# A change to a kernel

A Trainium2 kernel in raw Bass. Each change is traced through the code before it is run; then its result is given, and at the end why.

## The inputs

From the reference program:

~~~python
kernel_name = 'mk_macaron_d1_jaxref_r8_b13800'
_drawn_inputs = setup_inputs
def setup_inputs(seed: int=0):
    np.random.seed(seed)
    _w = jnp.asarray
    def _L0_attn_setup():
        import math
        import jax, jax.numpy as jnp
        import numpy as np
        HEADS = 16
        key = jax.random.key(seed)
        k1, k2, k3, k4, k5 = jax.random.split(key, 5)
        B, S, D = (2, 256, 128)
        return {'x': jax.random.normal(k1, (B, S, D), dtype=jnp.float32), 'Wqkv': jax.random.normal(k2, (3 * D, D), dtype=jnp.float32) * (1.0 / math.sqrt(D)), 'bqkv': jax.random.normal(k3, (3 * D,), dtype=jnp.float32) * 0.02, 'Wo': jax.random.normal(k4, (D, D), dtype=jnp.float32) * (1.0 / math.sqrt(D)), 'bo': jax.random.normal(k5, (D,), dtype=jnp.float32) * 0.02}
    _L0_attn_in = _L0_attn_setup()
    def _L0_ffn_setup():
        import jax, jax.numpy as jnp
        import numpy as np
        D_MODEL = 128
        D_MLP = 512
        N_EXPERTS = 8
        TOP_K = 2
        BATCH = 1
        POS = 256
        key = jax.random.key(seed)
        k0, k1, k2, k3, k4 = jax.random.split(key, 5)
        s = 0.02
        x = jax.random.normal(k0, (BATCH, POS, D_MODEL), jnp.float32)
        W_gate = jax.random.normal(k1, (D_MODEL, N_EXPERTS), jnp.float32) * s
        We_gate = jax.random.normal(k2, (N_EXPERTS, D_MODEL, D_MLP), jnp.float32) * s
        We_in = jax.random.normal(k3, (N_EXPERTS, D_MODEL, D_MLP), jnp.float32) * s
        We_out = jax.random.normal(k4, (N_EXPERTS, D_MLP, D_MODEL), jnp.float32) * s
        return {'x': x, 'W_gate': W_gate, 'We_gate': We_gate, 'We_in': We_in, 'We_out': We_out}
    _L0_ffn_in = _L0_ffn_setup()
    _d = {'L0_attn_x': _L0_attn_in['x'], 'L0_attn_Wqkv': _L0_attn_in['Wqkv'], 'L0_attn_bqkv': _L0_attn_in['bqkv'], 'L0_attn_Wo': _L0_attn_in['Wo'], 'L0_attn_bo': _L0_attn_in['bo'], 'L0_ffn_W_gate': _L0_ffn_in['W_gate'], 'L0_ffn_We_gate': _L0_ffn_in['We_gate'], 'L0_ffn_We_in': _L0_ffn_in['We_in'], 'L0_ffn_We_out': _L0_ffn_in['We_out']}
    _x0 = _d['L0_attn_x']
    _d['L0_attn_x'] = jax.random.normal(jax.random.fold_in(jax.random.key(seed), 1), (4, 512, 128), dtype=_x0.dtype)
    del _x0
    return _d
def setup_inputs(seed=0):
    import zlib
    import numpy as np
    out = dict(_drawn_inputs(seed))
    spreads = {}
    factors = {'L0_attn_bqkv': 5.671,
     'L0_attn_bo': 2.837,
     'L0_ffn_W_gate': 8.0,
     'L0_ffn_We_gate': 7.041,
     'L0_ffn_We_in': 7.02,
     'L0_ffn_We_out': 7.017}
    for name, (base, spread) in spreads.items():
        noise = np.random.default_rng([zlib.crc32(name.encode()), seed]).standard_normal(out[name].shape)
        drawn = base * np.exp(spread * noise) if base else spread * noise
        out[name] = jnp.asarray(drawn.astype(out[name].dtype))
    for name, factor in factors.items():
        out[name] = (out[name] * factor).astype(out[name].dtype)
    return out
~~~

## The kernel

This version passes the check below. Parts that the changes do not touch are left out, as marked.

~~~python
import concourse.bass as bass
from concourse import mybir
from contextlib import ExitStack
B, S, D = 4, 512, 128
HEADS, HD = 16, 8
F, E = 512, 8
P = 128
TILES = B * S // P
SLOTS = -(-(2 * TILES + E - 1) // 4) * 4
BLK = S // HEADS
NB = P // BLK
G = D // HD
GC = P // BLK
NC = G // GC
KROWS = 3 * HD
WE = 3072
EPS = 1e-5
def tile_no(it, c):
    return c if it is None else it * 4 + c
def half_no(it, c):
    return c // 2 if it is None else it * 2 + c // 2
def quarter_no(it, c):
    return c // 4 if it is None else it + c // 4
def wait(eng, sem, value):
    if isinstance(value, int) and value <= 0:
        return
    eng.wait_ge(sem, value)
def wait_apart(eng, sem, value, ready):
    value = value if isinstance(value, int) else eng.snap(value)
    eng.wait_ge(ready, 1)
    eng.wait_ge(sem, value)
def macaron_kernel(nc, x_in, w_gate_up, w_down, w_att, w_router, b_qk, b_v, b_o, out,
                   slot_x, slot_y, qk_hop, max_hop, att_hop):
    f32, f32r, bf16 = mybir.dt.float32, mybir.dt.float32r, mybir.dt.bfloat16
    i32, u32 = mybir.dt.int32, mybir.dt.uint32
    ALU = mybir.AluOpType
    ACT = mybir.ActivationFunctionType
    X = mybir.AxisListType.X
    ds = bass.ds
    ctx = ExitStack()
    with ctx:
        def sb(name, shape, dt=f32):
            return ctx.enter_context(nc.sbuf_tensor(name, shape, dt))
        def ps(name, shape):
            return ctx.enter_context(nc.psum_tensor(name, shape, f32))
        def sem(name):
            return ctx.enter_context(nc.semaphore(name))
# ... lines 48 to 64 left out
        thr = sb("thr", [P, TILES])
        slot_j = sb("slot_j", [1, SLOTS])
        before = sb("before", [P, E, E])
        halves = sb("halves", [P, 12])
# ... lines 69 to 71 left out
        rs = sb("rs", [P, TILES, 4])
        lgB = sb("lgB", [P, 4, E])
        lg = sb("lg", [P, TILES, E])
        r1 = sb("r1", [P, TILES, E])
        r2 = sb("r2", [P, TILES, E])
        one1 = sb("one1", [P, TILES, E])
        one2 = sb("one2", [P, TILES, E])
        sel = sb("sel", [P, TILES, E], bf16)
        m1 = sb("m1", [P, TILES])
        m2 = sb("m2", [P, TILES])
# ... lines 82 to 89 left out
        mm = sb("mm", [P, E, E])
        se = sb("se", [1, SLOTS, E])
        sef = sb("sef", [1, SLOTS])
        slot_w = sb("slot_w", [1, SLOTS], i32)
        posf = sb("posf", [P, TILES, 2])
        pos = sb("pos", [P, TILES, 2], u32)
        wts = sb("wts", [P, TILES, 2])
        pos_now = sb("pos_now", [P, 2, 2], u32)
        yg = sb("yg", [P, 2, 2, D])
        xn_t = sb("xn_t", [P, 2, D])
# ... lines 100 to 110 left out
        oA = sb("oA", [P, P])
        yB = sb("yB", [P, D])
        stage = big[:, 0:4 * 1536].rearrange("p (r c) -> p r c", r=4)
        zeros = big[:, 6144:8192]
        xg = big[:, 0:512].rearrange("p (r c) -> p r c", r=4)
        s_act = big[:, 512:1536].rearrange("p (r c) -> p r c", r=2)
        h_act = big[:, 1536:2560].rearrange("p (r c) -> p r c", r=2)
        y_out = big[:, 2560:2816].rearrange("p (r c) -> p r c", r=2)
        prob = big[:, :].rearrange("p (a b c s) -> p a b c s", a=2, b=NB, c=2)
        hT_h = stack[:, 0:1024].rearrange("p (r c) -> p r c", r=2)
        hT_l = stack[:, 1024:2048].rearrange("p (r c) -> p r c", r=2)
        xg_h = xT_split[:, 0:256].rearrange("p (r c) -> p r c", r=2)
        xg_l = xT_split[:, 256:512].rearrange("p (r c) -> p r c", r=2)
        xr_h = xT_split[:, 512:1024]
        xr_l = xT_split[:, 1024:1536]
        def q_st(r, rows=KROWS + 1):
            return stack[32 * r:32 * r + rows, 0:2048].rearrange("p (b s) -> p b s", b=NB)
        def k_st(r, rows=KROWS + 1):
            return stack[32 * r:32 * r + rows, 2048:4096].rearrange("p (b s) -> p b s", b=NB)
        S0 = ps("S0", [P, 512])
        S1 = ps("S1", [P, 512])
        ST0 = ps("ST0", [P, 1024])
        ST1 = ps("ST1", [P, 1024])
        PVB = ps("PVB", [P, 512])
        MISC = ps("MISC", [P, 512])
        SB = [S0, S1]
        ST = [ST0, ST1]
        gate_p = [S0[:, :], S1[:, :]]
        up_p = [ST0[:, 0:512], ST0[:, 512:1024]]
        hT_p = [ST1[:, 0:512], ST1[:, 512:1024]]
        xg_p = PVB[:, 0:P]
        y_p = MISC[:, 0:2 * D]
        x_loaded, small_loaded, w_raw = sem("x_loaded"), sem("small_loaded"), [sem(f"w_raw{i}") for i in range(4)]
        zero_ready, zeroed = sem("zero_ready"), sem("zeroed")
        const_ready, pool_step = sem("const_ready"), sem("pool_step")
        w_hi_done, w_lo_done = sem("w_hi_done"), sem("w_lo_done")
        small_hi, small_done = sem("small_hi"), sem("small_done")
        dve_step = sem("dve_step")
        class Phase:
            def __init__(self, f):
                for name in ("stats", "rstd", "xn", "xT", "xhi", "xlo", "logit", "lgB", "lg", "gap", "exp2",
                             "sel", "rank", "pos", "slotw", "sent",
                             "xgT", "xgh", "xgl", "gate", "up", "silu", "h", "hT", "hTh", "hTl", "outp", "yB", "y", "half"):
                    self.__dict__[name] = sem(f"{name}_{f}")
                self.xg = [sem(f"xg{r}_{f}") for r in range(4)]
                self.stored = [sem(f"stored{r}_{f}") for r in range(2)]
                self.gathered = [sem(f"gathered{r}_{f}") for r in range(2)]
                self.combined = sem(f"combined_{f}")
                self.pos_now = sem(f"pos_now_{f}")
        ffn = [Phase(0), Phase(1)]
        a_stats, a_rstd, a_xn, a_xT, a_xah, a_xaf, a_xal = map(sem, (
            "a_stats", "a_rstd", "a_xn", "a_xT", "a_xah", "a_xaf", "a_xal"))
        a_qkv, a_qkh, a_qkl, a_v = map(sem, ("a_qkv", "a_qkh", "a_qkl", "a_v"))
        a_hop = sem("a_hop")
        a_stacked = [sem(f"a_stacked{r}") for r in range(4)]
        a_s, a_max = sem("a_s"), sem("a_max")
        a_mT, a_negm, a_mhop = sem("a_mT"), sem("a_negm"), sem("a_mhop")
        a_mrow = [sem(f"a_mrow{r}") for r in range(4)]
        a_st, a_exp, a_pv, a_o = sem("a_st"), sem("a_exp"), sem("a_pv"), sem("a_o")
        a_ohop, a_nd = sem("a_ohop"), sem("a_nd")
        a_vals, a_vh, a_vl, a_op, a_oB, a_oA, a_x = map(sem, (
            "a_vals", "a_vh", "a_vl", "a_op", "a_oB", "a_oA", "a_x"))
        stored_out = sem("stored_out")
        a_pool_step, a_ob, a_bn, a_rec = map(sem, ("a_pool_step", "a_ob", "a_bn", "a_rec"))
        class Steps:
            def __init__(self, eng, s):
                self.eng, self.s, self.n = eng, s, 0
            def link(self, ins):
                self.n += 1
                ins.then_inc(self.s, 1)
                self.eng.wait_ge(self.s, self.n)
        def sync_program(sp):
            sp.dma_start(x_sb[:, :, :], x_in.rearrange("(n p) d -> p n d", p=P)).then_inc(x_loaded, 16)
            sp.dma_start(w_small[:, :], w_att).then_inc(small_loaded, 16)
            sp.dma_start(bqk_sb[:, :], b_qk).then_inc(small_loaded, 16)
            sp.dma_start(bv_sb[:, :], b_v).then_inc(small_loaded, 16)
            sp.dma_start(bo_sb[:, :], b_o).then_inc(small_loaded, 16)
            with sp.Fori(0, E // 4) as it:
                for r in range(4):
                    sp.wait_ge(w_lo_done, it * 4)
                    sp.dma_start(stage[:, r, 0:1024].rearrange("p (k f) -> p k f", k=2),
                                 w_gate_up[ds(it * 4 + r, 1)].rearrange("e k p f -> p (e k) f")).then_inc(w_raw[r], 16)
                    sp.dma_start(stage[:, r, 1024:1536].rearrange("p (c d) -> p c d", c=4),
                                 w_down[ds(it * 4 + r, 1)].rearrange("e (c p) d -> p (e c) d", p=P)).then_inc(w_raw[r], 16)
            sp.wait_ge(zero_ready, 1)
            for a in range(0, SLOTS, 8):
                sp.dma_start(slot_x[a * P:(a + 8) * P, :].rearrange("(n p) d -> p n d", p=P),
                             zeros[:, 0:1024].rearrange("p (n d) -> p n d", d=D)).then_inc(zeroed, 16)
            slots_sp(sp, 0)
            attention_sp(sp)
            slots_sp(sp, 1)
            q = ffn[1]
            with sp.Fori(0, TILES // 4) as it:
                sp.wait_ge(q.combined, it * 4 + 4)
                sp.dma_start(out.rearrange("(n p) d -> p n d", p=P)[:, ds(it * 4, 4), :],
                             x_sb[:, ds(it * 4, 4), :]).then_inc(stored_out, 16)
            sp.wait_ge(stored_out, 16 * (TILES // 4))
        def slots_sp(sp, f):
            q = ffn[f]
            def load(it, c):
                j, r = tile_no(it, c), c % 4
                wait(sp, q.xgT, j - 3 if not isinstance(j, int) or j >= 4 else 0)
                sp.dma_start(xg[:, r, :], slot_x[ds(j * P, P), :]).then_inc(q.xg[r], 16)
            def store(it, c):
                j, r = tile_no(it, c), c % 2
                sp.wait_ge(q.y, j + 1)
                sp.dma_start(slot_y[ds(j * P, P), :], y_out[:, r, :]).then_inc(q.stored[r], 16)
            sp.wait_ge(q.sent, 16 * 2 * TILES)
            if f == 0:
                sp.wait_ge(w_lo_done, E)
            else:
                sp.wait_ge(a_pv, 2 * TILES)
            for c in range(4):
                load(None, c)
            with sp.Fori(0, SLOTS // 4 - 1) as it:
                for c in range(4):
                    load(it, c + 4)
                    store(it, c)
            for c in range(4):
                store(None, SLOTS - 4 + c)
            if f == 0:
                pass
        def attention_sp(sp):
            def stack_in(it, c):
                n, r = tile_no(it, c), c % 4
                sp.wait_ge(a_qkl, n + 1)
                sp.dma_start(qk_hop.rearrange("a p t -> p a t"),
                             qk_hl[:, :, :, :].rearrange("p h k (b t) -> p (h k b) t", t=BLK).bitcast(f32))\
                    .then_inc(a_hop, 16)
                sp.wait_ge(a_hop, n * 16 + 16)
                wait(sp, a_st, n * 8 - 24 if not isinstance(n, int) or n >= 4 else 0)
                src = qk_hop.rearrange("(h k b) (d g) t -> h k d b (g t)", h=2, k=2, d=HD)
                for part, (qs, ks) in enumerate(((0, 0), (1, 0), (0, 1))):
                    for dst, k, s in ((q_st, 0, qs), (k_st, 1, ks)):
                        sp.dma_start(stack_rows(dst, r, part).bitcast(f32), src[s, k]).then_inc(a_stacked[r], 16)
            def stack_rows(which, r, part):
                base = 0 if which is q_st else 2048
                return stack[32 * r + part * HD:32 * r + (part + 1) * HD, base:base + 2048].rearrange(
                    "p (b s) -> p b s", b=NB)
            def max_in(it, c):
                n, r = tile_no(it, c), c % 4
                sp.wait_ge(a_negm, n + 1)
                sp.dma_start(max_hop, neg_m[:, :].bitcast(f32)).then_inc(a_mhop, 16)
                sp.wait_ge(a_mhop, n * 16 + 16)
                row = stack[32 * r + KROWS:32 * r + KROWS + 1, 0:2048]
                sp.dma_start(row.bitcast(f32), max_hop.rearrange("(o a) s -> o (a s)", o=1)).then_inc(a_mrow[r], 16)
            def out_hop(it, c):
                n = tile_no(it, c)
                sp.wait_ge(a_o, n + 1)
                sp.dma_start(att_hop, o_sb[:, :]).then_inc(a_ohop, 16)
                sp.wait_ge(a_ohop, n * 16 + 16)
                wait(sp, a_vals, n)
                src = att_hop.rearrange("(b k d) (g t) -> k (d g) b t", b=NB, k=4, g=G)
                for k in range(2):
                    sp.dma_start(nd[:, k, :].rearrange("p (b t) -> p b t", b=NB), src[k]).then_inc(a_nd, 16)
            def turn(it, c, i=None):
                i = c if it is None else None
                ok = lambda n: it is not None or 0 <= n < TILES
                if ok(c - 1):
                    out_hop(it, c - 1)
                if ok(c + 1):
                    max_in(it, c + 1)
                if ok(c + 3):
                    stack_in(it, c + 3)
            for_turns(sp, turn)
        def for_turns(eng, turn):
            for c in range(-3, 1):
                turn(None, c)
            with eng.Fori(0, 3) as it:
                for c in range(1, 5):
                    turn(it, c)
            for c in range(13, 17):
                turn(None, c)
        def gpsimd_program(pool):
            st = Steps(pool, pool_step)
# ... lines 286 to 301 left out
            pool.iota(thr[:, :], pattern=[[P, TILES]], base=0, channel_multiplier=0,
                      allow_small_or_imprecise_dtypes=True)
            pool.iota(slot_j[:, :], pattern=[[1, SLOTS]], base=0, channel_multiplier=0,
                      allow_small_or_imprecise_dtypes=True).then_inc(const_ready, 1)
            pool.wait_ge(const_ready, 1)
            for f in range(2):
                route_pool(pool, st, f)
                if f == 0:
                    pool.wait_ge(zeroed, 16 * (SLOTS // 8))
                scatter_pool(pool, f)
                if f == 0:
                    attention_pool(pool, st)
            q = ffn[1]
            for r in range(2):
                pool.wait_ge(q.stored[r], 16 * SLOTS // 2)
            for c in range(2):
                gather(pool, 1, c, 1, c)
# ... lines 319 to 321 left out
        def rstd_chain(pool, link, m, r):
            c = [halves[:, k * 4:k * 4 + m.shape[1]] for k in range(3)]
            link(pool.tensor_tensor(out=r[:, :, 1], in0=m[:, :, 1], in1=c[2], op=ALU.add))
            link(pool.tensor_tensor(out=r[:, :, 0], in0=r[:, :, 1], in1=c[0], op=ALU.pow))
            link(pool.tensor_tensor(out=r[:, :, 2], in0=r[:, :, 0], in1=r[:, :, 0], op=ALU.mult))
            link(pool.tensor_tensor(out=r[:, :, 2], in0=r[:, :, 2], in1=r[:, :, 1], op=ALU.mult))
            link(pool.tensor_tensor(out=r[:, :, 2], in0=r[:, :, 2], in1=c[0], op=ALU.mult))
            link(pool.tensor_tensor(out=r[:, :, 2], in0=r[:, :, 2], in1=c[1], op=ALU.add))
            return pool.tensor_tensor(out=r[:, :, 3], in0=r[:, :, 2], in1=r[:, :, 0], op=ALU.mult)
        def route_pool(pool, st, f):
            q = ffn[f]
            for i in range(TILES // 4):
                pool.wait_ge(q.stats, i + 1)
                rstd_chain(pool, st.link, mv[:, 4 * i:4 * i + 4, :], rs[:, 4 * i:4 * i + 4, :]).then_inc(q.rstd, 1)
        def scatter_pool(pool, f):
            q = ffn[f]
            pool.wait_ge(q.pos, 1)
            for n in range(TILES):
                for k in range(2):
                    pool.indirect_dma_start(slot_x, bass.IndirectOffsetOnAxis(ap=pos[:, n, k:k + 1], axis=0),
                                            xn_all[:, n, :], None).then_inc(q.sent, 16)
        def gather(pool, f, n, turn_no, r):
            q = ffn[f]
            wait(pool, q.combined, n - 1)
            pool.tensor_copy(out=pos_now[:, r, :], in_=pos[:, ds(n, 1), :].rearrange("p a k -> p (a k)"))\
                .then_inc(q.pos_now, 1)
            pool.wait_ge(q.pos_now, n + 1)
            pool.tensor_tensor(out=carrier[:, :], in0=halves[:, 0:1], in1=halves[:, 0:1], op=ALU.add)
            for k in range(2):
                pool.indirect_dma_start(yg[:, r, k, :], None, slot_y,
                                        bass.IndirectOffsetOnAxis(ap=pos_now[:, r, k:k + 1], axis=0))\
                    .then_inc(q.gathered[r], 16)
        def attention_pool(pool, st):
            q = ffn[0]
            for r in range(2):
                pool.wait_ge(q.stored[r], 16 * SLOTS // 2)
            def rest(it, c):
                n = tile_no(it, c)
                pool.wait_ge(a_stats, n + 1)
                steps = [0]
                def link(ins):
                    steps[0] += 1
                    ins.then_inc(a_pool_step, 1)
                    pool.wait_ge(a_pool_step, n * 6 + steps[0])
                rstd_chain(pool, link, mv[:, 0:1, :], rs[:, 0:1, :]).then_inc(a_rstd, 1)
            def residual(it, c):
                n = tile_no(it, c)
                pool.wait_ge(a_oA, n + 1)
                xt = x_sb[:, ds(n, 1), :].rearrange("p a d -> p (a d)")
                pool.tensor_tensor(out=oA[:, :], in0=oA[:, :], in1=bo_sb[:, :], op=ALU.add).then_inc(a_ob, 1)
                pool.wait_ge(a_ob, n + 1)
                pool.tensor_tensor(out=xt, in0=xt, in1=oA[:, :], op=ALU.add).then_inc(a_x, 1)
            def turn(it, c):
                ok = lambda n: it is not None or 0 <= n < TILES
                if ok(c + 3):
                    gather(pool, 0, tile_no(it, c + 3), half_no(it, c + 3) + 1, (c + 3) % 2)
                    rest(it, c + 3)
                if ok(c - 1):
                    residual(it, c - 1)
            for_turns(pool, turn)
        def scalar_program(act):
# ... lines 383 to 386 left out
            for f in range(2):
                route_act(act, f)
                if f == 0:
                    with act.Fori(0, E // 4) as it:
                        for r in range(4):
                            act.wait_ge(w_raw[r], it * 32 + 32)
                            we = w_exp[:, ds(it * 4 + r, 1), :].rearrange("p a c -> p (a c)")
                            act.activation(we[:, 0:2048].rearrange("p (k h f) -> p k h f", k=2, h=2)[:, :, 0, :],
                                           stage[:, r, 0:1024].rearrange("p (k f) -> p k f", k=2), ACT.Copy)
                            act.activation(we[:, 2048:3072].rearrange("p (c h d) -> p c h d", c=4, h=2)[:, :, 0, :],
                                           stage[:, r, 1024:1536].rearrange("p (c d) -> p c d", c=4), ACT.Copy).then_inc(w_hi_done, 1)
                slots_act(act, f)
                if f == 0:
                    attention_act(act)
        def route_act(act, f):
            q = ffn[f]
            for i in range(TILES // 4):
                act.wait_ge(q.xT, i + 1)
                wait(act, q.logit, i)
                act.activation(xr_h, S0[:, :], ACT.Copy).then_inc(q.xhi, 1)
                act.wait_ge(q.logit, i + 1)
                wait(act, q.lg, i)
                act.activation(lgB[:, :, :], S1[:, 0:64].rearrange("p (k h e) -> p k h e", k=4, h=2)[:, :, 1, :],
                               ACT.Copy).then_inc(q.lgB, 1)
            act.wait_ge(q.gap, 1)
            act.activation(e2[:, :], e2[:, :], ACT.Exp).then_inc(q.exp2, 1)
        def slots_act(act, f):
            q = ffn[f]
            def turn(it, c):
                ok = lambda n: it is not None or 0 <= n < SLOTS
                j = tile_no(it, c)
                if ok(c + 1):
                    act.wait_ge(q.xgT, j + 2)
                    wait(act, q.up, j)
                    act.activation(xg_h[:, (c + 1) % 2, :], xg_p, ACT.Copy).then_inc(q.xgh, 1)
                if ok(c):
                    act.wait_ge(q.gate, j + 1)
                    wait(act, q.h, j - 1)
                    act.activation(s_act[:, c % 2, :], gate_p[c % 2], ACT.Silu).then_inc(q.silu, 1)
                if ok(c - 1):
                    act.wait_ge(q.hT, j)
                    wait(act, q.outp, j - 2)
                    act.activation(hT_h[:, (c - 1) % 2, :], hT_p[(c - 1) % 2], ACT.Copy).then_inc(q.hTh, 1)
                if ok(c - 2):
                    act.wait_ge(q.outp, j - 1)
                    wait(act, q.y, j - 2)
                    act.activation(yB[:, :], y_p[:, D:2 * D], ACT.Copy).then_inc(q.yB, 1)
            slot_turns(act, turn)
        def slot_turns(eng, turn):
            for c in range(-1, 2):
                turn(None, c)
            with eng.Fori(0, SLOTS // 4 - 1) as it:
                for c in range(2, 6):
                    turn(it, c)
            for c in range(SLOTS - 2, SLOTS + 2):
                turn(None, c)
        def attention_act(act):
            def exps(it, c, k):
                n, cp, b = tile_no(it, c), k // NB, k % NB
                act.wait_ge(a_st, n * 8 + k + 1)
                wait(act, a_pv, n * 2 + cp - 1)
                act.activation(prob[:, cp, b, :, :].rearrange("p c s -> p (c s)"), ST[k % 2][:, :], ACT.Exp,
                               scale=HD ** -0.5).then_inc(a_exp, 1)
            def negm(it, c):
                n = tile_no(it, c)
                act.wait_ge(a_mT, n + 1)
                wait(act, a_mhop, n * 16)
                act.activation(neg_m[:, :], MISC[0:NB * NC, 0:P], ACT.Copy, scale=-1.0).then_inc(a_negm, 1)
            def xa_evac(it, c):
                n = tile_no(it, c)
                act.wait_ge(a_xT, n + 1)
                wait(act, a_qkv, n)
                act.activation(xa_f[:, :], MISC[:, 0:P], ACT.Copy).then_inc(a_xaf, 1)
                act.activation(xa[:, 0, :], MISC[:, 0:P], ACT.Copy).then_inc(a_xah, 1)
            def qk_evac(it, c):
                n = tile_no(it, c)
                act.wait_ge(a_qkv, n + 1)
                wait(act, a_hop, n * 16)
                for k in range(2):
                    ins = act.activation(qk_hl[:, 0, k, :], MISC[:, P * (k + 1):P * (k + 2)], ACT.Identity,
                                         bias=bqk_sb[:, k:k + 1])
                ins.then_inc(a_qkh, 1)
            def o_evac(it, c):
                n = tile_no(it, c)
                act.wait_ge(a_pv, n * 2 + 2)
                wait(act, a_ohop, n * 16)
                act.activation(o_sb[:, :], PVB[:, :], ACT.Copy).then_inc(a_o, 1)
            def vals_hi(it, c):
                n = tile_no(it, c)
                act.wait_ge(a_vals, n + 1)
                wait(act, a_op, n)
                act.activation(vh[:, 0, :], vals[:, :], ACT.Copy).then_inc(a_vh, 1)
            def op_evac(it, c):
                n = tile_no(it, c)
                act.wait_ge(a_op, n + 1)
                wait(act, a_oA, n)
                act.activation(oB[:, :], MISC[:, P:2 * P], ACT.Copy).then_inc(a_oB, 1)
            def turn(it, c):
                ok = lambda n: it is not None or 0 <= n < TILES
                for k in range(8):
                    if ok(c):
                        exps(it, c, k)
                    if k == 1 and ok(c + 1):
                        negm(it, c + 1)
                    if k == 2 and ok(c - 1):
                        o_evac(it, c - 1)
                    if k == 3 and ok(c + 3):
                        xa_evac(it, c + 3)
                    if k == 5 and ok(c + 3):
                        qk_evac(it, c + 3)
                if ok(c - 1):
                    vals_hi(it, c - 1)
                    op_evac(it, c - 1)
            for_turns(act, turn)
        def vector_program(dve):
            st = Steps(dve, dve_step)
            dve.wait_ge(const_ready, 1)
            for f in range(2):
# ... lines 505 to 513 left out
                if f == 0:
                    with dve.Fori(0, E // 4) as it:
                        for r in range(4):
                            dve.wait_ge(w_hi_done, it * 4 + r + 1)
                            we = w_exp[:, ds(it * 4 + r, 1), :].rearrange("p a c -> p (a c)")
                            gu = we[:, 0:2048].rearrange("p (k h f) -> p k h f", k=2, h=2)
                            dn = we[:, 2048:3072].rearrange("p (c h d) -> p c h d", c=4, h=2)
                            dve.tensor_tensor(gu[:, :, 1, :], stage[:, r, 0:1024].rearrange("p (k f) -> p k f", k=2),
                                              gu[:, :, 0, :].bitcast(f32), ALU.subtract)
                            dve.tensor_tensor(dn[:, :, 1, :], stage[:, r, 1024:1536].rearrange("p (c d) -> p c d", c=4),
                                              dn[:, :, 0, :].bitcast(f32), ALU.subtract).then_inc(w_lo_done, 1)
                slots_dve(dve, f)
                if f == 0:
                    attention_dve(dve)
            q = ffn[1]
            with dve.Fori(0, TILES // 2) as it:
                for c in range(2):
                    combine(dve, 1, it * 2 + c, it + 1, c)
        def combine(dve, f, n, turn_no, r):
            q = ffn[f]
            dve.wait_ge(q.gathered[r], turn_no * 32)
            xt = x_sb[:, ds(n, 1), :].rearrange("p a d -> p (a d)")
            w = wts[:, ds(n, 1), :].rearrange("p a k -> p (a k)")
            dve.scalar_tensor_tensor(out=xt, in0=yg[:, r, 0, :], scalar=w[:, 0:1], in1=xt, op0=ALU.mult, op1=ALU.add)\
                .then_inc(q.half, 1)
            dve.wait_ge(q.half, n + 1)
            dve.scalar_tensor_tensor(out=xt, in0=yg[:, r, 1, :], scalar=w[:, 1:2], in1=xt, op0=ALU.mult, op1=ALU.add)\
                .then_inc(q.combined, 1)
        def norm_dve(dve, st, f):
            q = ffn[f]
# ... lines 544 to 547 left out
            for i in range(TILES // 4):
# ... lines 549 to 551 left out
                for k in range(4):
                    ins = dve.bn_aggr(mv[:, 4 * i + k, :], st6[:, 4 * i + k, :])
                ins.then_inc(q.stats, 1)
            for i in range(TILES // 4):
                dve.wait_ge(q.rstd, i + 1)
                for k in range(4):
                    n = 4 * i + k
                    ins = dve.tensor_scalar(out=xn_all[:, n, :], in0=x_sb[:, n, :], scalar1=mv[:, n, 0:1],
                                            scalar2=rs[:, n, 3:4], op0=ALU.subtract, op1=ALU.mult)
                ins.then_inc(q.xn, 1)
        def route_dve(dve, st, f):
            q = ffn[f]
            link = st.link
            for i in range(TILES // 4):
                dve.wait_ge(q.xhi, i + 1)
                dve.tensor_tensor(xr_l, S0[:, :], xr_h.bitcast(f32), ALU.subtract).then_inc(q.xlo, 1)
                dve.wait_ge(q.lgB, i + 1)
                ins = dve.tensor_tensor(lg[:, 4 * i:4 * i + 4, :],
                                        S1[:, 0:64].rearrange("p (k h e) -> p k h e", k=4, h=2)[:, :, 0, :],
                                        lgB[:, :, :], ALU.add)
                ins.then_inc(q.lg, 1)
            dve.wait_ge(q.lg, TILES // 4)
            te = [P, TILES, E]
            wide = lambda a: a.unsqueeze(2).to_broadcast(te)
            rev_b = rev[:, :].unsqueeze(1).to_broadcast(te)
            def first_of_max(logits, m, one):
                link(dve.tensor_reduce(m[:, :], logits, X, ALU.max))
                link(dve.tensor_tensor(r1[:, :, :], logits, wide(m[:, :]), ALU.is_equal))
                link(dve.tensor_tensor(r1[:, :, :], r1[:, :, :], rev_b, ALU.mult))
                link(dve.tensor_reduce(kk[:, :], r1[:, :, :], X, ALU.max))
                link(dve.tensor_tensor(one[:, :, :], r1[:, :, :], wide(kk[:, :]), ALU.is_equal))
            first_of_max(lg[:, :, :], m1, one1)
            link(dve.scalar_tensor_tensor(out=r2[:, :, :], in0=one1[:, :, :], scalar=-3e38, in1=lg[:, :, :],
                                          op0=ALU.mult, op1=ALU.add))
            first_of_max(r2[:, :, :], m2, one2)
            dve.tensor_tensor(e2[:, :], m2[:, :], m1[:, :], ALU.subtract).then_inc(q.gap, 1)
            dve.tensor_tensor(sel[:, :, :], one1[:, :, :], one2[:, :, :], ALU.add).then_inc(q.sel, 1)
            dve.wait_ge(q.exp2, 1)
            link(dve.tensor_scalar(out=kk[:, :], in0=e2[:, :], scalar1=1.0, scalar2=2.0, op0=ALU.add, op1=ALU.mult))
            link(dve.reciprocal(wts[:, :, 0], kk[:, :]))
            link(dve.tensor_tensor(wts[:, :, 1], wts[:, :, 0], e2[:, :], ALU.mult))
            dve.wait_ge(q.rank, 1)
            link(dve.tensor_copy(n_e[:, :], MISC[:, 128:128 + E]))
            link(dve.tensor_tensor(cmp[:, :, :], thr[:, :].unsqueeze(1).to_broadcast([P, E, TILES]),
                                   n_e[:, :].unsqueeze(2).to_broadcast([P, E, TILES]), ALU.is_lt))
            link(dve.tensor_reduce(sl_e[:, :], cmp[:, :, :], X, ALU.add))
            link(dve.tensor_tensor(mm[:, :, :], before[:, :, :], sl_e[:, :].unsqueeze(1).to_broadcast([P, E, E]), ALU.mult))
            link(dve.tensor_reduce(off[:, :], mm[:, :, :], X, ALU.add))
            dve.tensor_tensor(incl[:, :], off[:, :], sl_e[:, :], ALU.add)
            link(dve.tensor_scalar(out=offs[:, :], in0=off[:, :], scalar1=float(P), scalar2=None, op0=ALU.mult))
            link(dve.tensor_tensor(r1[:, :, :], MISC[:, 0:P].rearrange("p (n e) -> p n e", e=E),
                                   offs[:, :].unsqueeze(1).to_broadcast(te), ALU.add))
            dve.tensor_tensor(r2[:, :, :], r1[:, :, :], one1[:, :, :], ALU.mult)
            link(dve.tensor_tensor(r1[:, :, :], r1[:, :, :], one2[:, :, :], ALU.mult))
            dve.tensor_reduce(posf[:, :, 0], r2[:, :, :], X, ALU.add)
            link(dve.tensor_reduce(posf[:, :, 1], r1[:, :, :], X, ALU.add))
            dve.tensor_copy(pos[:, :, :], posf[:, :, :]).then_inc(q.pos, 1)
            link(dve.tensor_tensor(se[:, :, :], incl[0:1, :].unsqueeze(1).to_broadcast([1, SLOTS, E]),
                                   slot_j[:, :].unsqueeze(2).to_broadcast([1, SLOTS, E]), ALU.is_le))
            link(dve.tensor_reduce(sef[:, :], se[:, :, :], X, ALU.add))
            link(dve.tensor_scalar(out=sef[:, :], in0=sef[:, :], scalar1=float(E - 1), scalar2=float(WE),
                                   op0=ALU.min, op1=ALU.mult))
            dve.tensor_copy(slot_w[:, :], sef[:, :]).then_inc(q.slotw, 1)
        def slots_dve(dve, f):
            q = ffn[f]
            def turn(it, c):
                ok = lambda n: it is not None or 0 <= n < SLOTS
                j = tile_no(it, c)
                if ok(c + 1):
                    dve.wait_ge(q.xgh, j + 2)
                    dve.tensor_tensor(xg_l[:, (c + 1) % 2, :], xg_p, xg_h[:, (c + 1) % 2, :].bitcast(f32),
                                      ALU.subtract).then_inc(q.xgl, 1)
                if ok(c):
                    dve.wait_ge(q.silu, j + 1)
                    dve.wait_ge(q.up, j + 1)
                    wait(dve, q.hT, j - 1)
                    dve.tensor_tensor(h_act[:, c % 2, :], up_p[c % 2], s_act[:, c % 2, :], ALU.mult).then_inc(q.h, 1)
                if ok(c - 1):
                    dve.wait_ge(q.hTh, j)
                    dve.tensor_tensor(hT_l[:, (c - 1) % 2, :], hT_p[(c - 1) % 2], hT_h[:, (c - 1) % 2, :].bitcast(f32),
                                      ALU.subtract).then_inc(q.hTl, 1)
                if ok(c - 2):
                    dve.wait_ge(q.yB, j - 1)
                    if it is not None:
                        dve.wait_ge(q.stored[c % 2], half_no(it, c - 2) * 16)
                    elif c - 2 >= 2:
                        dve.wait_ge(q.stored[c % 2], (c - 2) // 2 * 16)
                    dve.tensor_tensor(y_out[:, c % 2, :], y_p[:, 0:D], yB[:, :], ALU.add).then_inc(q.y, 1)
            slot_turns(dve, turn)
        def attention_dve(dve):
            def norm(it, c):
                n = tile_no(it, c)
                combine(dve, 0, n, half_no(it, c) + 1, c % 2)
                wait_apart(dve, ffn[0].combined, n + 1, const_ready)
                dve.bn_stats(st6[:, 0, :], x_sb[:, ds(n, 1), :].rearrange("p a d -> p (a d)")).then_inc(a_bn, 1)
                wait_apart(dve, a_bn, n + 1, const_ready)
                dve.bn_aggr(mv[:, 0, :], st6[:, 0, :]).then_inc(a_stats, 1)
            def xn(it, c):
                n = tile_no(it, c)
                dve.wait_ge(a_rstd, n + 1)
                dve.tensor_scalar(out=xn_t[:, c % 2, :], in0=x_sb[:, ds(n, 1), :].rearrange("p a d -> p (a d)"),
                                  scalar1=mv[:, 0, 0:1], scalar2=rs[:, 0, 3:4], op0=ALU.subtract, op1=ALU.mult)\
                    .then_inc(a_xn, 1)
            def xa_lo(it, c):
                n = tile_no(it, c)
                dve.wait_ge(a_xah, n + 1)
                dve.tensor_tensor(xa[:, 1, :], xa_f[:, :], xa[:, 0, :].bitcast(f32), ALU.subtract).then_inc(a_xal, 1)
            def qk_lo(it, c):
                n = tile_no(it, c)
                dve.wait_ge(a_qkh, n + 1)
                for k in range(2):
                    ins = dve.scalar_tensor_tensor(out=qk_hl[:, 1, k, :], in0=MISC[:, P * (k + 1):P * (k + 2)],
                                                   scalar=bqk_sb[:, k:k + 1], in1=qk_hl[:, 0, k, :].bitcast(f32),
                                                   op0=ALU.add, op1=ALU.subtract)
                ins.then_inc(a_qkl, 1)
                dve.tensor_tensor(v_st[:, c % 4, :, :, 0:HD],
                                  MISC[:, 3 * P:4 * P].rearrange("p (b c d) -> p b c d", b=NB, c=NC),
                                  bv_sb[:, :].rearrange("p (c d) -> p c d", c=NC).unsqueeze(1).to_broadcast([P, NB, NC, HD]),
                                  ALU.add).then_inc(a_v, 1)
            def row_max(it, c, u):
                n = tile_no(it, c)
                dve.wait_ge(a_s, n * 16 + u + 1)
                dve.tensor_reduce(mx[:, c % 2, u:u + 1], SB[u % 2][:, :], X, ALU.max).then_inc(a_max, 1)
            def normalise(it, c):
                n = tile_no(it, c)
                dve.wait_ge(a_nd, n * 32 + 32)
                dve.reciprocal(nd[:, 1, :], nd[:, 1, :]).then_inc(a_rec, 1)
                dve.wait_ge(a_rec, n + 1)
                dve.tensor_tensor(vals[:, :], nd[:, 0, :], nd[:, 1, :], ALU.mult).then_inc(a_vals, 1)
                dve.wait_ge(a_vh, n + 1)
                dve.tensor_tensor(vh[:, 1, :], vals[:, :], vh[:, 0, :].bitcast(f32), ALU.subtract).then_inc(a_vl, 1)
            def project(it, c):
                n = tile_no(it, c)
                dve.wait_ge(a_oB, n + 1)
                wait(dve, a_x, n)
                dve.tensor_tensor(oA[:, :], MISC[:, 0:P], oB[:, :], ALU.add).then_inc(a_oA, 1)
            def turn(it, c):
                ok = lambda n: it is not None or 0 <= n < TILES
                if ok(c + 3):
                    norm(it, c + 3)
                for u in range(16):
                    if ok(c + 2):
                        row_max(it, c + 2, u)
                    if u == 3 and ok(c + 3):
                        xn(it, c + 3)
                    if u == 7 and ok(c + 3):
                        xa_lo(it, c + 3)
                    if u == 11 and ok(c + 3):
                        qk_lo(it, c + 3)
                if ok(c - 1):
                    normalise(it, c - 1)
                    project(it, c - 1)
            for_turns(dve, turn)
        def tensor_program(pe):
            pe.wait_ge(const_ready, 1)
            for f in range(2):
                route_pe(pe, f)
                slots_pe(pe, f)
                if f == 0:
                    attention_pe(pe)
        def route_pe(pe, f):
            q = ffn[f]
            for i in range(TILES // 4):
                pe.wait_ge(q.xn, i + 1)
                wait(pe, q.xlo, i)
                for k in range(4):
                    ins = pe.transpose(S0[:, P * k:P * (k + 1)], xn_all[:, 4 * i + k, :], ident[:, :])
                ins.then_inc(q.xT, 1)
                pe.wait_ge(q.xlo, i + 1)
                if i == 0 and f == 0:
                    pe.wait_ge(small_done, 1)
                wait(pe, q.lg, i)
                for k in range(4):
                    pe.matmul(S1[:, 16 * k:16 * k + 16], xr_h[:, P * k:P * (k + 1)], w_r[:, :], start=True, stop=False)
                    ins = pe.matmul(S1[:, 16 * k:16 * k + 16], xr_l[:, P * k:P * (k + 1)], w_r[:, :], start=False, stop=True)
                ins.then_inc(q.logit, 1)
            pe.wait_ge(q.sel, 1)
            flat = sel[:, :, :].rearrange("p n e -> p (n e)")
            pe.matmul(MISC[:, 0:P], upper[:, :], flat, start=True, stop=False)
            for s in range(1, TILES):
                pe.matmul(MISC[:, E * s:P], ones_b[:, :], flat[:, 0:P - E * s], start=False, stop=(s == TILES - 1))
            for n in range(TILES):
                ins = pe.matmul(MISC[:, P:P + E], ones_b[:, :], flat[:, E * n:E * n + E], start=(n == 0), stop=(n == TILES - 1))
            ins.then_inc(q.rank, 1)
        def slots_pe(pe, f):
            q = ffn[f]
            pe.wait_ge(q.slotw, 1)
            pe.wait_ge(w_lo_done, E)
            flat = w_exp[:, :, :].rearrange("p e c -> p (e c)")
            def turn(it, c):
                ok = lambda n: it is not None or 0 <= n < SLOTS
                j = tile_no(it, c)
                if ok(c):
                    w_up = pe.value_load(slot_w[0:1, ds(j, 1)], min_val=0, max_val=WE * (E - 1))
                if ok(c - 2):
                    w_down = pe.value_load(slot_w[0:1, ds(j - 2, 1)], min_val=0, max_val=WE * (E - 1))
                if ok(c):
                    wait(pe, q.xgl, j + 1)
                if ok(c + 1):
                    pe.wait_ge(q.xg[(c + 1) % 4], quarter_no(it, c + 1) * 16 + 16)
                    pe.transpose(xg_p, xg[:, (c + 1) % 4, :], ident[:, :]).then_inc(q.xgT, 1)
                if ok(c):
                    xh, xl = xg_h[:, c % 2, :], xg_l[:, c % 2, :]
                    for dst, free, done, base in ((gate_p[c % 2], q.silu, q.gate, 0), (up_p[c % 2], q.h, q.up, 1024)):
                        wait(pe, free, j - 1)
                        pe.matmul(dst, xh, flat[:, ds(w_up + base, F)], start=True, stop=False)
                        pe.matmul(dst, xh, flat[:, ds(w_up + (base + F), F)], start=False, stop=False)
                        pe.matmul(dst, xl, flat[:, ds(w_up + base, F)], start=False, stop=True).then_inc(done, 1)
                if ok(c - 1):
                    pe.wait_ge(q.h, j)
                    wait(pe, q.hTl, j - 2)
                    r = (c - 1) % 2
                    for k in range(4):
                        ins = pe.transpose(hT_p[r][:, P * k:P * (k + 1)], h_act[:, r, P * k:P * (k + 1)], ident[:, :])
                    ins.then_inc(q.hT, 1)
                if ok(c - 2):
                    pe.wait_ge(q.hTl, j - 1)
                    wait(pe, q.y, j - 2)
                    r = c % 2
                    for k in range(4):
                        for part, src in enumerate((hT_h, hT_l)):
                            ins = pe.matmul(y_p, src[:, r, P * k:P * (k + 1)], flat[:, ds(w_down + (2048 + 256 * k), 2 * D)],
                                            start=(k == 0 and part == 0), stop=(k == 3 and part == 1))
                    ins.then_inc(q.outp, 1)
            slot_turns(pe, turn)
        def attention_pe(pe):
            def cols(t, b, c=None):
                t = t[:, b, :]
                return t if c is None else t[:, P * c:P * (c + 1)]
            def scores_for_max(it, c, u):
                n, r = tile_no(it, c), c % 4
                b, ch = u // NC, u % NC
                if u == 0:
                    pe.wait_ge(a_stacked[r], quarter_no(it, c) * 96 + 96)
                wait(pe, a_max, n * 16 + u - 1)
                pe.matmul(SB[u % 2][:, :], cols(q_st(r, KROWS), b, ch), cols(k_st(r, KROWS), b),
                          start=True, stop=True).then_inc(a_s, 1)
            def scores(it, c, k):
                n, r = tile_no(it, c), c % 4
                cp, b = k // NB, k % NB
                if k == 0:
                    pe.wait_ge(a_mrow[r], quarter_no(it, c) * 16 + 16)
                wait(pe, a_exp, n * 8 + k - 1)
                for cc in range(2):
                    ins = pe.matmul(ST[k % 2][:, 512 * cc:512 * (cc + 1)], cols(k_st(r), b, 2 * cp + cc), cols(q_st(r), b),
                                    start=True, stop=True)
                ins.then_inc(a_st, 1)
            def values(it, c, cp):
                n = tile_no(it, c)
                pe.wait_ge(a_exp, n * 8 + 4 * cp + 4)
                if cp == 0:
                    pe.wait_ge(a_v, n + 1)
                    wait(pe, a_o, n)
                for cc in range(2):
                    for b in range(NB):
                        ins = pe.matmul(PVB[32 * b:32 * b + 32, :], v_st[:, c % 4, b, 2 * cp + cc, :], prob[:, cp, b, cc, :],
                                        start=(cp == 0 and cc == 0), stop=(cp == 1 and cc == 1))
                ins.then_inc(a_pv, 1)
            def max_t(it, c):
                n = tile_no(it, c)
                pe.wait_ge(a_max, n * 16 + 16)
                pe.transpose(MISC[0:NB * NC, 0:P], mx[:, c % 2, :], ident[:, :]).then_inc(a_mT, 1)
            def x_t(it, c, after_m):
                n = tile_no(it, c)
                pe.wait_ge(a_xn, n + 1)
                if after_m:
                    pe.wait_ge(a_negm, n - 1)
                pe.transpose(MISC[:, 0:P], xn_t[:, c % 2, :], ident[:, :]).then_inc(a_xT, 1)
# ... lines 820 to 833 left out
            def project(it, c):
                n = tile_no(it, c)
                pe.wait_ge(a_vl, n + 1)
                pe.matmul(MISC[:, 0:2 * P], vh[:, 0, :], w_o[:, :], start=True, stop=False)
                pe.matmul(MISC[:, 0:2 * P], vh[:, 1, :], w_o[:, :], start=False, stop=True).then_inc(a_op, 1)
            def turn(it, c):
                ok = lambda n: it is not None or 0 <= n < TILES
                n = tile_no(it, c)
                for k in range(8):
                    if ok(c):
                        scores(it, c, k)
                    if ok(c + 2):
                        scores_for_max(it, c + 2, 2 * k)
                        scores_for_max(it, c + 2, 2 * k + 1)
                    if k == 1 and ok(c - 1):
                        values(it, c - 1, 1)
                    if k == 1 and ok(c + 1):
                        if ok(c - 2) and (it is not None and c >= 2 or it is None):
                            pe.wait_ge(a_oA, n - 1)
                        elif it is not None:
                            pe.wait_ge(a_oA, n - 1)
                        wait(pe, a_v, n + 3 if ok(c + 2) else TILES)
                        max_t(it, c + 1)
                    if k == 2 and ok(c + 3):
                        if c + 3 > 0 or it is not None:
                            wait(pe, a_v, n + 3)
                        x_t(it, c + 3, ok(c + 1))
                    if k == 4 and ok(c + 3):
                        qkv(it, c + 3)
                    if k == 5 and ok(c):
                        values(it, c, 0)
                if ok(c - 1):
                    if ok(c + 3):
                        pe.wait_ge(a_v, n + 4)
                    elif ok(c + 1):
                        pe.wait_ge(a_negm, n + 2)
                    project(it, c - 1)
# ... lines 871 to 877 left out
_OUT_SHAPE = (B, S, D)
def kernel(**inputs):
# ... lines 880 to 901 left out
    aps = {k: nc.dram_tensor(k, v.shape, f32, kind="ExternalInput").ap() for k, v in arrays.items()}
    out = nc.dram_tensor("out", (B * S, D), f32, kind="ExternalOutput").ap()
    scratch = [nc.dram_tensor(n, s, f32, kind="Internal").ap() for n, s in (
# ... lines 905 to 911 left out
~~~

## The check

Each version is built for the chip and then run in the instruction-level simulator with its race detector on. The run must end, and the outputs must be finite and agree with the reference within bounds. A version can fail by a data race, a semaphore race, a deadlock, NaN or inf, wrong values, a read of memory that it has not written, or a refusal by the build. The simulator fills memory that was never written with NaN and refuses most reads of bytes that still belong to an earlier tile.

## Change 1, to the kernel above

~~~diff
--- before.py
+++ after.py
@@ -148,15 +148,25 @@
         dve_step = sem("dve_step")
         class Phase:
             def __init__(self, f):
-                for name in ("stats", "rstd", "xn", "xT", "xhi", "xlo", "logit", "lgB", "lg", "gap", "exp2",
-                             "sel", "rank", "pos", "slotw", "sent",
-                             "xgT", "xgh", "xgl", "gate", "up", "silu", "h", "hT", "hTh", "hTl", "outp", "yB", "y", "half"):
-                    self.__dict__[name] = sem(f"{name}_{f}")
+                self.stats, self.rstd, self.xn, self.xT = (
+                    sem(f"stats_{f}"), sem(f"rstd_{f}"), sem(f"xn_{f}"), sem(f"xT_{f}"))
+                self.xhi, self.xlo, self.logit, self.lgB = (
+                    sem(f"xhi_{f}"), sem(f"xlo_{f}"), sem(f"logit_{f}"), sem(f"lgB_{f}"))
+                self.lg, self.gap, self.exp2, self.sel = (
+                    sem(f"lg_{f}"), sem(f"gap_{f}"), sem(f"exp2_{f}"), sem(f"sel_{f}"))
+                self.rank, self.pos, self.slotw, self.sent = (
+                    sem(f"rank_{f}"), sem(f"pos_{f}"), sem(f"slotw_{f}"), sem(f"sent_{f}"))
+                self.xgT, self.xgh, self.xgl, self.gate = (
+                    sem(f"xgT_{f}"), sem(f"xgh_{f}"), sem(f"xgl_{f}"), sem(f"gate_{f}"))
+                self.up, self.silu, self.h, self.hT = (
+                    sem(f"up_{f}"), sem(f"silu_{f}"), sem(f"h_{f}"), sem(f"hT_{f}"))
+                self.hTh, self.hTl, self.outp, self.yB = (
+                    sem(f"hTh_{f}"), sem(f"hTl_{f}"), sem(f"outp_{f}"), sem(f"yB_{f}"))
+                self.y, self.half, self.combined, self.pos_now = (
+                    sem(f"y_{f}"), sem(f"half_{f}"), sem(f"combined_{f}"), sem(f"pos_now_{f}"))
                 self.xg = [sem(f"xg{r}_{f}") for r in range(4)]
                 self.stored = [sem(f"stored{r}_{f}") for r in range(2)]
                 self.gathered = [sem(f"gathered{r}_{f}") for r in range(2)]
-                self.combined = sem(f"combined_{f}")
-                self.pos_now = sem(f"pos_now_{f}")
         ffn = [Phase(0), Phase(1)]
         a_stats, a_rstd, a_xn, a_xT, a_xah, a_xaf, a_xal = map(sem, (
             "a_stats", "a_rstd", "a_xn", "a_xT", "a_xah", "a_xaf", "a_xal"))
@@ -185,13 +195,13 @@
             sp.dma_start(bqk_sb[:, :], b_qk).then_inc(small_loaded, 16)
             sp.dma_start(bv_sb[:, :], b_v).then_inc(small_loaded, 16)
             sp.dma_start(bo_sb[:, :], b_o).then_inc(small_loaded, 16)
-            with sp.Fori(0, E // 4) as it:
-                for r in range(4):
-                    sp.wait_ge(w_lo_done, it * 4)
-                    sp.dma_start(stage[:, r, 0:1024].rearrange("p (k f) -> p k f", k=2),
-                                 w_gate_up[ds(it * 4 + r, 1)].rearrange("e k p f -> p (e k) f")).then_inc(w_raw[r], 16)
-                    sp.dma_start(stage[:, r, 1024:1536].rearrange("p (c d) -> p c d", c=4),
-                                 w_down[ds(it * 4 + r, 1)].rearrange("e (c p) d -> p (e c) d", p=P)).then_inc(w_raw[r], 16)
+            for e in range(E):
+                r = e % 4
+                wait(sp, w_lo_done, e - 3)
+                sp.dma_start(stage[:, r, 0:1024].rearrange("p (k f) -> p k f", k=2),
+                             w_gate_up[e:e + 1].rearrange("e k p f -> p (e k) f")).then_inc(w_raw[r], 16)
+                sp.dma_start(stage[:, r, 1024:1536].rearrange("p (c d) -> p c d", c=4),
+                             w_down[e:e + 1].rearrange("e (c p) d -> p (e c) d", p=P)).then_inc(w_raw[r], 16)
             sp.wait_ge(zero_ready, 1)
             for a in range(0, SLOTS, 8):
                 sp.dma_start(slot_x[a * P:(a + 8) * P, :].rearrange("(n p) d -> p n d", p=P),
@@ -433,12 +443,12 @@
                     act.activation(yB[:, :], y_p[:, D:2 * D], ACT.Copy).then_inc(q.yB, 1)
             slot_turns(act, turn)
         def slot_turns(eng, turn):
-            for c in range(-1, 2):
+            for c in range(-1, 4):
                 turn(None, c)
-            with eng.Fori(0, SLOTS // 4 - 1) as it:
-                for c in range(2, 6):
+            with eng.Fori(0, SLOTS // 4 - 2) as it:
+                for c in range(4, 8):
                     turn(it, c)
-            for c in range(SLOTS - 2, SLOTS + 2):
+            for c in range(SLOTS - 4, SLOTS + 2):
                 turn(None, c)
         def attention_act(act):
             def exps(it, c, k):
@@ -632,10 +642,7 @@
                                       ALU.subtract).then_inc(q.hTl, 1)
                 if ok(c - 2):
                     dve.wait_ge(q.yB, j - 1)
-                    if it is not None:
-                        dve.wait_ge(q.stored[c % 2], half_no(it, c - 2) * 16)
-                    elif c - 2 >= 2:
-                        dve.wait_ge(q.stored[c % 2], (c - 2) // 2 * 16)
+                    wait(dve, q.stored[c % 2], half_no(it, c - 2) * 16)
                     dve.tensor_tensor(y_out[:, c % 2, :], y_p[:, 0:D], yB[:, :], ALU.add).then_inc(q.y, 1)
             slot_turns(dve, turn)
         def attention_dve(dve):
~~~

### Trace

1. The diff, hunk by hunk.
- Hunk 1 (`Phase.__init__`): the name loop becomes tuple assignments; `combined` and `pos_now` move into the last tuple. Touches semaphore creation only.
- Hunk 2 (`sync_program`): `sp.Fori(0, E // 4)` becomes the Python loop `for e in range(E)`; the wait on `w_lo_done` goes from `it * 4` to `e - 3`; `ds(it * 4 + r, 1)` becomes `e:e + 1`. Touches `stage`, `w_raw[r]`, `w_lo_done`.
- Hunk 3 (`slot_turns`): prologue -1..3, loop of `SLOTS // 4 - 2` trips with c in 4..7, epilogue from `SLOTS - 4` to `SLOTS + 1`. Used by ACT, DVE and PE.
- Hunk 4 (`slots_dve`): the two-branch wait on `q.stored[c % 2]` becomes one `wait(dve, q.stored[c % 2], half_no(it, c - 2) * 16)`. Guards `y_out`.

2. Hunk 1. Is a name lost or bound to the wrong semaphore? The old list holds 30 names, plus `combined` and `pos_now`: 32. The new code has 8 tuples of 4: 32. Tuple by tuple the left names match the strings on the right: stats/rstd/xn/xT, xhi/xlo/logit/lgB, lg/gap/exp2/sel, rank/pos/slotw/sent, xgT/xgh/xgl/gate, up/silu/h/hT, hTh/hTl/outp/yB, y/half/combined/pos_now. The count per phase stays at 32 + 4 + 2 + 2 = 40. Only the creation order of `combined` and `pos_now` moves, and every use goes by attribute.

3. Hunk 2, the values. For e = 0..3, `e - 3` is -3, -2, -1, 0, and `wait` returns on `value <= 0`, so nothing is emitted; the old code waited for 0, always met. For e = 4, 5, 6, 7 the waits are 1, 2, 3, 4; the old code waited for 4 each time. The removed block carried no other wait.

4. Can the load of expert e overwrite `stage[:, r, :]` while expert e - 4 is still being read? The readers are two ACT copies and two DVE subtractions per expert. `w_lo_done` is raised only by the second DVE op, `dn[:, :, 1, :] ... .then_inc(w_lo_done, 1)`, once per expert in the order 0..7. So `w_lo_done >= e - 3` means experts 0..e - 4 are counted: e = 4 needs expert 0 (slot 0), e = 7 needs expert 3 (slot 3), the last user of each slot.
- The `gu` subtraction of the same expert has no increment of its own. The Trainium skill, "PSUM — Partial Sum Buffer", states that the ScalarE and VectorE queues are strict FIFO and that an increment attached to an engine instruction fires on its completion. The `gu` read of columns 0:1024 is thus over when the `dn` op behind it has completed. That page warns about increments on a trailing nop; here the increment sits on the tensor op.
- The ACT reads precede: `dve.wait_ge(w_hi_done, it * 4 + r + 1)` stands before both subtractions, and `w_hi_done` rides on the second ACT copy.
The overwrite is ordered behind all four reads.

5. Is the wait `act.wait_ge(w_raw[r], it * 32 + 32)` still unambiguous? Each expert puts two DMAs, 32 counts, on `w_raw[r]`. The Trainium skill, "DMA: Bandwidth & Descriptors", warns that a later DMA on a shared semaphore can fill the count of an earlier one. Expert r + 4 is issued only after `w_lo_done >= r + 1`, which follows `w_hi_done >= r + 1`, which follows ACT passing its wait at 32. The value 32 comes from expert r alone, 64 from both. No cycle forms: e = 4 needs only the processing of expert 0, whose loads were issued earlier on SP.

6. The sources. `w_gate_up[e:e + 1]` keeps the leading dimension of size 1, so `"e k p f -> p (e k) f"` gives [128, 2, 512], matching `stage[:, r, 0:1024]` with k = 2. `w_down[e:e + 1]` gives [128, 4, 128], matching 512 columns with c = 4. The shapes of these arguments are formed in `kernel`, whose lines are left out; the slice covers the same elements as the `ds` it replaces. Both are plain copies issued from SP.

7. Hunk 3, coverage. TILES = 16, and SLOTS = ceil(39 / 4) * 4 = 40. Prologue: j = -1..3. Loop: 8 trips, j = it * 4 + c; it = 0 gives 4..7, it = 4 gives 20..23, it = 7 gives 32..35. Epilogue: c = 36..41. Each of -1..41 occurs once, as with the old split (-1..1, 2..37, 38..41).

8. Inside the loop `ok` is always true, so slots j + 1, j, j - 1, j - 2 must lie in 0..39: the smallest is 2, the largest 36. Parities are taken from c; since it * 4 is a multiple of 4, `c % 2`, `(c + 1) % 4` equal those of j.
- `quarter_no(it, c + 1) * 16 + 16` on `q.xg`: c = 4, it = 0 is slot 5, ring 1, value (0 + 1) * 16 + 16 = 32, the second load of ring 1. c = 7, it = 7 is slot 36, ring 0, (7 + 2) * 16 + 16 = 160, the tenth. Static c = 3 is slot 4, ring 0, 32; c = 38 is slot 39, ring 3, 160.
- Inside the loop the smallest waits are `j - 2` = 2, all positive.

9. The turns that turned static: 2, 3, 36, 37. Do skipped waits matter? At c = 2: `wait(act, q.outp, 0)`, `wait(act, q.y, 0)`, `wait(pe, q.hTl, 0)`, `wait(pe, q.y, 0)` are dropped; each guards a first use (`hT_h[:, 1, :]`, `yB`, `hT_p[1]`, `y_p`) and a wait for 0 ordered nothing before. At c = 3 these are waits for 1. `pe.wait_ge(q.hTl, j - 1)` and `act.wait_ge(q.outp, j - 1)` are 1 at c = 2. `value_load` reads `slot_w` at ds(0, 1), ds(1, 1), up to ds(39, 1), within [1, 40], after `pe.wait_ge(q.slotw, 1)`. Four more static turns add `value_load` calls outside the loop, at most two per turn; the Trainium skill does not say how many registers PE offers, so this stays a small open build risk that the printed lines do not turn into a fault.

10. Hunk 4. Turn j writes slot s = j - 2 into `y_out[:, c % 2, :]`, parity of s. `store` of slot s raises `q.stored[s % 2]` by 16 after `sp.wait_ge(q.y, s + 1)`. The write of slot s must follow the store of s - 2, the (s // 2)-th on that ring.
- c = 2, 3: `half_no(None, 0)`, `half_no(None, 1)` are 0, skipped; first writes, the same as the old `elif c - 2 >= 2`.
- it = 0, c = 4: slot 2, (0 + 1) * 16 = 16; c = 7: slot 5, (0 + 2) * 16 = 32.
- it = 7, c = 7: slot 33, (14 + 2) * 16 = 256 = 16 * 16.
- c = 41: slot 39, 19 * 16 = 304.
In the loop the value is an expression, so `wait` emits it. The store of slot s cannot start before DVE has written s, so one DMA at most is in flight per ring.

11. Weighing. Hunks 1, 3 and 4 leave the sequence of instructions and wait values as it was, less waits for 0. Only hunk 2 loosens an order. The riskiest new access is the DMA of expert 4 into `stage[:, 0, :]` while ACT and DVE still work on slots 1..3; those slots are disjoint 1536-column ranges of `big`, and slot 0 is closed by `wait(sp, w_lo_done, e - 3)` with value 1. The version is expected to build, finish and match the reference, with register use in the longer static turns as the remaining doubt.

Verdict before the run: it passes the check (chance of passing: 88 in 100).

### Result

The version passed the check.

## Why change 1 passed

A near version deadlocked:

~~~text
DeadlockException: Deadlock detected!
simulate(): machine quiescent with 8 timeline(s) still parked — deadlock:
  The program has branches, so an instruction said to be still to come may never run.
  Core 0: PE is stuck at I-4285 (Matmult, kernel.py:759): xg0_0 (Sem147) is 160 and must be >= 176. Everything found on this core that adds to it has run; SP I-107 (DMACopy, kernel.py:223) is the last in program order.
  Core 0: ACT is stuck at I-1492 (EventSemaphore, just before kernel.py:431): xgT_0 (Sem131) is 40 and must be >= 41. PE I-3982 (Matmult, kernel.py:759) adds 1 on each pass of its loop, and PE is stuck in that loop at I-4285; 3 more instructions would add to it.
[cut]
~~~

From that version to this one:

~~~diff
--- before.py
+++ after.py
@@ -446,8 +446,8 @@
             for c in range(-1, 4):
                 turn(None, c)
-            with eng.Fori(0, SLOTS // 4 - 1) as it:
+            with eng.Fori(0, SLOTS // 4 - 2) as it:
                 for c in range(4, 8):
                     turn(it, c)
-            for c in range(SLOTS, SLOTS + 2):
+            for c in range(SLOTS - 4, SLOTS + 2):
                 turn(None, c)
         def attention_act(act):
~~~

The easiest place to break was the re-cut of `slot_turns`. The deciding rule comes from the code: `ok = lambda n: it is not None or 0 <= n < SLOTS` checks no bound inside the hardware loop. Every loop turn j must therefore keep slot j + 1 within 0..39 by itself (SLOTS = 40).

`eng.Fori(0, SLOTS // 4 - 2)` gives 8 trips, j = 4..35, highest slot 36. `range(SLOTS - 4, SLOTS + 2)` runs turns 36..41 statically, where `ok` drops slot 40.

The near version ran 9 trips, up to j = 39. There PE ran `pe.wait_ge(q.xg[(c + 1) % 4], quarter_no(it, c + 1) * 16 + 16)` with it = 8, c = 7: ring 0, (8 + 2) * 16 + 16 = 176. `slots_sp` loads ring 0 ten times (slots 0, 4, ..., 36), which gives 160. The message matches: xg0_0 is 160 and must be >= 176 at I-4285. ACT's `act.wait_ge(q.xgT, j + 2)` asks for 41 against 40 transposes.

The one loosened order, `wait(sp, w_lo_done, e - 3)`, still holds expert e until expert e - 4, the last user of that `stage` slot, is counted. The simulator pass settles nothing about a chip (not run).

The trace in hindsight. The forecast was right. Steps 7 and 8 decided it: turns -1..41 once each, loop slots within 2..36, last `q.xg` wait 160.

Step 10 has one false phrase: turns 2, 3 skipped "the same as the old `elif c - 2 >= 2`". In the old split those turns lay inside the loop, took `if it is not None` and emitted a wait for 0.

Step 4 inferred VectorE completion order from a page stating FIFO queues; the race detector accepted it, the chip is not run. Step 6 rested on left-out lines of `kernel`. The build settles step 9's register doubt.

To carry over. When the split between static turns and a hardware loop moves, and the bound check is switched off inside the loop, compute the furthest look-ahead index of the last trip. Compare its wait value with the total that the producer ever adds.
